# A change to a kernel

A Trainium2 kernel in Tile. Each change is traced through the code before it is run; then its result is given, and at the end why.

## The kernel

This version passes the check below. Parts that the changes do not touch are left out, as marked.

~~~python
from contextlib import ExitStack
import concourse.bass as bass
import concourse.tile as tile
from concourse import mybir
from concourse._compat import with_exitstack
F32 = mybir.dt.float32
I32 = mybir.dt.int32
AF = mybir.ActivationFunctionType
OP = mybir.AluOpType
AX = mybir.AxisListType
P = 128
D = 128
H = 2
C = D // H
MSG = 64
TD = 32
ED = TD + MSG
GT = 4
GE = GT * P
LOG_GE = 9
RW = MSG + 3
# ... lines 22 to 34 left out
T = 8
CE = T * P
NN = P // H
NC = 105
EW = ED + 1
MID = P // 2 - 1
BITS = 8
EC = ED + 2 * BITS
FW = 1 + D + EC
# ... lines 44 to 48 left out
def general(ctx: ExitStack, tc: tile.TileContext, x, src, dst, edge_attr_64, edge_weight, node_vec,
            time_w, time_b, conv1, conv2, bn_g, bn_b, out):
    nc = tc.nc
    N = x.shape[0]
    E = src.shape[0]
    NB = -(-N // P)
    NP = NB * P
    NF = N // P
    NR = N - NF * P
    EP = next(p for p in range(P, 0, -1) if E % p == 0)
    EC = E // EP
    G = E // GE + NB
    const = ctx.enter_context(tc.tile_pool(name="const", bufs=1))
    dram = ctx.enter_context(tc.tile_pool(name="dram", bufs=1, space=bass.MemoryType.DRAM))
# ... lines 63 to 72 left out
    ident = const.tile([P, P], F32, name="ident")
    nc.vector.tensor_scalar(ident, jp, 0.0, None, op0=OP.is_equal)
    before = const.tile([P, P], F32, name="before")
    nc.vector.tensor_scalar(before, jp, 0.0, None, op0=OP.is_gt)
    ones = const.tile([P, P], F32, name="ones")
    nc.vector.memset(ones, 1.0)
    row = const.tile([P, 1], F32, name="row")
    nc.gpsimd.iota(row, pattern=[[0, 1]], base=0, channel_multiplier=1, allow_small_or_imprecise_dtypes=True)
    row1 = const.tile([P, 1], F32, name="row1")
    nc.vector.tensor_scalar(row1, row, 1.0, None, op0=OP.add)
    def bcast(name, ap, n):
        t = const.tile([P, n], F32, name=name)
        nc.sync.dma_start(t, bass.AP(tensor=ap.tensor, offset=ap.offset, ap=[[0, P], [1, n]]))
# ... lines 86 to 92 left out
    dsti = op.tile([EP, EC], I32, name="dsti")
    nc.sync.dma_start(dsti, dst.rearrange("(p j) -> p j", j=EC))
    srci = op.tile([EP, EC], I32, name="srci")
    nc.sync.dma_start(srci, src.rearrange("(p j) -> p j", j=EC))
    ew = op.tile([EP, EC], F32, name="ew")
    nc.sync.dma_start(ew, edge_weight.rearrange("(p j) -> p j", j=EC))
# ... lines 99 to 109 left out
    for c, w in ((1, conv1), (2, conv2)):
# ... lines 111 to 114 left out
        for i, m in enumerate("kvs"):
            nc.sync.dma_start(wkvs[:, i, :], w["W" + m])
            b = w["b" + m]
            nc.sync.dma_start(bkvs[:, i, :], bass.AP(tensor=b.tensor, offset=b.offset, ap=[[0, P], [1, D]]))
# ... lines 119 to 124 left out
    tw = bcast("tw", time_w, TD)
    tb = bcast("tb", time_b, TD)
# ... lines 127 to 130 left out
    step = RW * GT * (-(-64 // GT))
    zeros = op.tile([P, step], F32, name="zeros")
    nc.gpsimd.memset(zeros, 0.0)
    for s in range(0, span, step):
        n = min(step, span - s)
        nc.scalar.dma_start(flat[:, s:s + n], zeros[:, :n])
    hi_i = op.tile([EP, EC], I32, name="hi_i")
    nc.vector.tensor_scalar(hi_i, dsti, 7, None, op0=OP.arith_shift_right)
    lo_i = op.tile([EP, EC], I32, name="lo_i")
    nc.vector.tensor_scalar(lo_i, dsti, P - 1, None, op0=OP.bitwise_and)
    hi = op.tile([EP, EC], F32, name="hi")
    nc.vector.tensor_copy(hi, hi_i)
    lo1 = op.tile([EP, EC], F32, name="lo1")
    nc.vector.tensor_scalar(lo1, lo_i, 1.0, None, op0=OP.add)
    srcf = op.tile([EP, EC], F32, name="srcf")
    nc.vector.tensor_copy(srcf, srci)
    with tc.tile_pool(name="ow", bufs=2) as ow, tc.tile_pool(name="ops", bufs=1, space=bass.MemoryType.PSUM) as ops:
        per = op.tile([EP, NB], F32, name="per")
        for b in range(NB):
            oh = ow.tile([EP, EC], F32, name="oh")
            nc.vector.tensor_scalar(oh, hi, float(b), None, op0=OP.is_equal, op1=OP.add, accum_out=per[:, b:b + 1])
# ... lines 152 to 156 left out
        nc.vector.tensor_scalar(ng_i, tot, float(GE - 1), None, op0=OP.add)
# ... lines 158 to 162 left out
        nc.vector.tensor_tensor_scan(sgi, ones[:, :NB], ng, 0.0, OP.mult, OP.add)
# ... lines 164 to 166 left out
        nc.vector.scalar_tensor_tensor(off, sg[:EP], float(GE), pre, op0=OP.mult, op1=OP.add)
# ... lines 168 to 171 left out
        for b in range(NB):
            nc.vector.scalar_tensor_tensor(blk, gi, sg[:, b:b + 1], blk, op0=OP.is_ge, op1=OP.add)
        rows = const.tile([P, G], I32, name="rows")
        nc.vector.tensor_scalar(rows, blk, float(P), row, op0=OP.mult, op1=OP.add)
        same = const.tile([P, G], F32, name="same")
# ... lines 177 to 180 left out
        posf = op.tile([EP, EC], F32, name="posf")
        nc.vector.memset(posf, -1.0)
        for b in range(NB):
            oh = ow.tile([EP, EC], F32, name="oh")
            nc.vector.tensor_scalar(oh, hi, float(b), None, op0=OP.is_equal)
            run = ow.tile([EP, EC], F32, name="run")
            nc.vector.tensor_tensor_scan(run, ones[:EP, 0:1].to_broadcast([EP, EC]), oh, off[:, b:b + 1],
                                         OP.mult, OP.add)
            hit = ow.tile([EP, EC], F32, name="hit")
            nc.vector.tensor_mul(hit, run, oh)
            nc.vector.tensor_add(posf, posf, hit)
        pos = op.tile([EP, EC], I32, name="pos")
        nc.vector.tensor_copy(pos, posf)
    skip = const.tile([P, NB, D], F32, name="skip")
    def project(c, b0, n, hT, kv_d, qt_d, work, psum):
        wq, bqs, wkvs, bkvs, _ = wt[c]
# ... lines 197 to 212 left out
    with tc.tile_pool(name="pw", bufs=2) as pw, tc.tile_pool(name="pps", bufs=2, space=bass.MemoryType.PSUM) as pps:
        for b0 in range(0, NB, 4):
            n = min(4, NB - b0)
            pt = pps.tile([P, GE], F32, name="pt")
            for i in range(n):
                nc.tensor.transpose(pt[:, i * P:(i + 1) * P], xall[:, b0 + i, :], ident)
            xt = pw.tile([P, GE], F32, name="xt")
            nc.scalar.copy(xt[:, :n * P], pt[:, :n * P])
            project(1, b0, n, xt[:, :n * P], kv1_d, qt1_d, pw, pps)
    ecols = max(j for j in range(1, 26) if EC % j == 0)
    ea3 = edge_attr_64.rearrange("(p j) d -> p j d", j=EC)
    with tc.tile_pool(name="rw", bufs=3) as rwp:
        for j0 in range(0, EC, ecols):
# ... lines 226 to 231 left out
            for j in range(ecols):
                s = nc.gpsimd.indirect_dma_start(
                    out=rec_d, out_offset=bass.IndirectOffsetOnAxis(ap=pos[:, j0 + j:j0 + j + 1], axis=0),
                    in_=r[:, j, :], in_offset=None)
                tc.declare_no_dep(s.ins, group="records", reason="each edge has a slot of its own")
                tc.add_to_no_dep_group("records", s.ins)
    order.close()
    srcs = const.tile([P, G, GT], I32, name="srcs")
    dloc = const.tile([P, G, GT], F32, name="dloc")
    def encode(r, kv, work):
        def t3(name):
            return work.tile([P, GT, TD], F32, name=name)
        shape = [P, GT, TD]
# ... lines 245 to 250 left out
        nc.vector.tensor_scalar(k, arg, INV_2PI, ROUND, op0=OP.mult, op1=OP.add)
        nc.vector.tensor_scalar(k, k, ROUND, None, op0=OP.subtract)
        for part in (PI_A, PI_B, PI_C):
            nc.vector.scalar_tensor_tensor(arg, k, -part, arg, op0=OP.mult, op1=OP.add)
# ... lines 255 to 258 left out
        for a in COS[-2:0:-1]:
            nc.vector.scalar_tensor_tensor(h, h, a, z, op0=OP.add, op1=OP.mult)
        nc.scalar.activation(r[:, :, :TD], h, AF.Copy, bias=COS[0])
    def conv(c, kv_d, qt_d, agg_d):
        we = wt[c][4]
        w = 2 * D + (c == 1)
        with ExitStack() as cs:
            load = cs.enter_context(tc.tile_pool(name=f"load{c}", bufs=3))
            work = cs.enter_context(tc.tile_pool(name=f"work{c}", bufs=3))
            state = cs.enter_context(tc.tile_pool(name=f"state{c}", bufs=2))
            p_tr = cs.enter_context(tc.tile_pool(name=f"p_tr{c}", bufs=3, space=bass.MemoryType.PSUM))
            p_s = cs.enter_context(tc.tile_pool(name=f"p_s{c}", bufs=2, space=bass.MemoryType.PSUM))
            p_pt = cs.enter_context(tc.tile_pool(name=f"p_pt{c}", bufs=2, space=bass.MemoryType.PSUM))
            p_av = cs.enter_context(tc.tile_pool(name=f"p_av{c}", bufs=1, space=bass.MemoryType.PSUM))
# ... lines 273 to 278 left out
            def front(g):
                rowsg = rows[:, g:g + 1]
                eat = load.tile([ED, GE], F32, name="eat")
                if c == 1:
                    r = load.tile([P, GT, TD + RW], F32, name="r")
                    nc.sync.dma_start(r[:, :, TD:], rec_d[g * GE:(g + 1) * GE, :].rearrange("(t p) d -> p t d", p=P))
                    nc.vector.tensor_copy(srcs[:, g, :], r[:, :, ED + 1])
# ... lines 286 to 288 left out
                qt = load.tile([P, P], F32, name="qt")
                nc.gpsimd.indirect_dma_start(out=qt, out_offset=None, in_=qt_d,
                                             in_offset=bass.IndirectOffsetOnAxis(ap=rowsg, axis=0))
                kv = load.tile([P, GT, w], F32, name="kv")
                for t in range(GT):
                    nc.gpsimd.indirect_dma_start(out=kv[:, t, :], out_offset=None, in_=kv_d,
                                                 in_offset=bass.IndirectOffsetOnAxis(ap=srcs[:, g, t:t + 1], axis=0))
                if c == 1:
                    encode(r, kv, work)
                    pe = p_tr.tile([P, GE], F32, name="pe", tag="tr")
                    for t in range(GT):
                        nc.tensor.transpose(pe[:ED, t * P:(t + 1) * P], r[:, t, :ED], ident)
# ... lines 301 to 309 left out
                for t in range(GT):
                    nc.tensor.transpose(pk[:, t * P:(t + 1) * P], kve[:, t, 0, :], ident)
# ... lines 312 to 314 left out
                for t in range(GT):
                    nc.tensor.transpose(pd[:, t * P:(t + 1) * P], dloc[:, g, t:t + 1].to_broadcast([P, P]), ident)
# ... lines 317 to 319 left out
            def back(g, qt, kve, kt, mask):
                nonlocal m, den, acc
                rowsg = rows[:, g:g + 1]
                s = work.tile([P, H, GE], F32, name="s")
                top = work.tile([P, H], F32, name="top")
                for h in range(H):
                    ps = p_s.tile([P, GE], F32, name="ps")
                    nc.tensor.matmul(ps, qt[h * C:(h + 1) * C, :], kt[h * C:(h + 1) * C, :], start=True, stop=True)
                    nc.vector.tensor_tensor_reduce(s[:, h, :], ps, mask, 1.0, MASKED, OP.add, OP.max,
                                                   top[:, h:h + 1])
                mp = work.tile([P, H], F32, name="mp")
                nc.vector.tensor_scalar(mp, m, same[:, g:g + 1], fresh[:, g:g + 1], op0=OP.mult, op1=OP.add)
# ... lines 332 to 337 left out
                keep = work.tile([P, H], F32, name="keep")
                nc.scalar.activation(keep, drop, AF.Exp)
                nc.vector.tensor_scalar(keep, keep, same[:, g:g + 1], None, op0=OP.mult)
                sums = work.tile([P, H], F32, name="sums")
                pv = p_av.tile([P, H, C], F32, name="pv")
                for h in range(H):
                    nc.scalar.activation(s[:, h, :], s[:, h, :], AF.Exp, bias=neg[:, h:h + 1],
                                         accum_out=sums[:, h:h + 1])
                    pp = p_pt.tile([P, GT, P], F32, name="pp")
                    for t in range(GT):
                        nc.tensor.transpose(pp[:, t, :], s[:, h, t * P:(t + 1) * P], ident)
                    pt = work.tile([P, GT, P], F32, name="pt")
                    nc.scalar.copy(pt, pp)
                    for t in range(GT):
                        nc.tensor.matmul(pv[:, h, :], pt[:, t, :], kve[:, t, 1, h * C:(h + 1) * C],
# ... lines 353 to 355 left out
                nc.vector.tensor_mul(den, old, keep)
# ... lines 357 to 359 left out
                nc.vector.tensor_mul(acc, old, keep[:, :, None].to_broadcast([P, H, C]))
# ... lines 361 to 367 left out
                nc.gpsimd.indirect_dma_start(out=agg_d, out_offset=bass.IndirectOffsetOnAxis(ap=rowsg, axis=0),
                                             in_=res, in_offset=None)
# ... lines 370 to 374 left out
    with ExitStack() as bs:
        one = bs.enter_context(tc.tile_pool(name="bn1", bufs=1))
        pw = bs.enter_context(tc.tile_pool(name="bnw", bufs=2))
        pps = bs.enter_context(tc.tile_pool(name="bnp", bufs=2, space=bass.MemoryType.PSUM))
        hT = one.tile([P, NP], F32, name="hT")
        for b0 in range(0, NB, 4):
# ... lines 381 to 384 left out
            pt = pps.tile([P, GE], F32, name="pt")
            for i in range(n):
                nc.tensor.transpose(pt[:, i * P:(i + 1) * P], a[:, i, :], ident)
            nc.scalar.copy(hT[:, b0 * P:(b0 + n) * P], pt[:, :n * P])
        mu = one.tile([P, 1], F32, name="mu")
        nc.vector.tensor_reduce(mu, hT[:, :N], AX.X, OP.add)
# ... lines 391 to 395 left out
        nc.vector.tensor_scalar(var, var, 1.0 / N, EPS, op0=OP.mult, op1=OP.add)
# ... lines 397 to 401 left out
        for b0 in range(0, NB, 4):
# ... lines 403 to 407 left out
    with tc.tile_pool(name="ln", bufs=2) as ln:
        nb = 7
        for b0 in range(0, NB, nb):
# ... lines 411 to 417 left out
            nc.vector.tensor_reduce(mean, y, AX.X, OP.add)
# ... lines 419 to 423 left out
            nc.vector.tensor_reduce(var, sq, AX.X, OP.add)
            nc.vector.tensor_scalar(var, var, 1.0 / D, EPS, op0=OP.mult, op1=OP.add)
# ... lines 426 to 435 left out
def load_features(nc, pl, mw, x, node_vec):
    N = x.shape[0]
    NF = N // P
    NR = N - NF * P
    xall = pl.xall = pl.hT[:, :NF * D].rearrange("p (b d) -> p b d", d=D)
    pl.cuts = list(zip(range(0, NF, 12), [*range(12, NF, 12), NF]))
    for b0, b1 in pl.cuts:
# ... lines 443 to 450 left out
def pass_features(nc, pl, mw, dram, N):
    NF = pl.xall.shape[1]
    pl.xv_d = dram.tile([N, 1 + D], F32, name="xv_d")
    rows = mw.tile([P, NF, 1 + D], F32, name="fxrows", bufs=1)
    nc.vector.tensor_copy(rows[:, :, 0], pl.times)
    to = pl.xv_d[:NF * P, :].rearrange("(p b) d -> p b d", b=NF)
    for i, (b0, b1) in enumerate(pl.cuts):
        (nc.scalar.copy if i % 2 else nc.vector.tensor_copy)(rows[:, b0:b1, 1:], pl.xall[:, b0:b1])
        nc.sync.dma_start(to[:, b0:b1], rows[:, b0:b1])
        yield
    if N > NF * P:
        nc.sync.dma_start(pl.xv_d[NF * P:N, :], pl.rest[:N - NF * P])
def room(nc, pl, const, c, w, brief=None):
    brief = brief or const
    wq, wk = (brief.tile([P, D], F32, name=f"{name}{c}") for name in ("fwq", "fwk"))
    web, ws = (const.tile([P, D], F32, name=f"{name}{c}") for name in ("fwe", "fws"))
    bq, bk = (const.tile([P, 1], F32, name=f"{name}{c}") for name in ("fbq", "fbk"))
    nc.gpsimd.memset(web[:32], 0.0)
    pl.raw[c] = (wq, wk, web, bq, bk)
    pl.web[c] = web
    pl.ws[c] = ws
    return ((wq, w["Wq"]), (wk, w["Wk"]), (web[P - EW:P - 1], w["We"]), (bq, w["bq"].rearrange("(p a) -> p a", a=1)),
            (bk, w["bk"].rearrange("(p a) -> p a", a=1)), (web[P - 1:], w["bv"].rearrange("(a d) -> a d", a=1)),
# ... lines 474 to 478 left out
def broadcast(nc, const, name, ap, n):
    t = const.tile([P, n], F32, name=name)
    nc.sync.dma_start(t, bass.AP(tensor=ap.tensor, offset=ap.offset, ap=[[0, P], [1, n]]))
    return t
def load_others(nc, pl, const, conv2, bn_g, bn_b):
    for i, (to, ap) in enumerate(pl.later):
        nc.sync.dma_start(to, ap)
        if i % 2:
            yield
    pl.bs2 = broadcast(nc, const, "fbs2", conv2["bs"], D)
    yield
    pl.bng = load_column(nc.sync, const, "fbng", bn_g)
    pl.bnb = load_column(nc.sync, const, "fbnb", bn_b)
    yield
def matrices(nc, pl, c, const, bank, brief=None):
    wq, wk, web, bq, bk = pl.raw[c]
    turned = []
    for i, w in enumerate((wq, wk, web)):
        pt = bank()
        nc.tensor.transpose(pt, w, pl.ident)
        t = (brief or const).tile([P, P], F32, name=f"ftr{c}{i}")
        if i < 2:
            nc.scalar.copy(t, pt)
        else:
            nc.vector.memset(t, 0.0)
            nc.vector.tensor_copy(t[:, :ED], pt[:, P - EW:P - 1])
            nc.vector.tensor_copy(t[:, ED:EW], bk)
        turned.append(t)
        yield
    wqt, wkt, wett = turned
    for i, kt in enumerate((wkt, wett)):
        for h in range(H):
# ... lines 511 to 519 left out
            pl.mats[c].append((a, b))
            yield
    if c == 0:
        pl.mats[c].append((pl.ws[0], pl.bs1))
def codes(nc, pl, const, mw, bank):
# ... lines 525 to 529 left out
    nc.vector.tensor_scalar(cn[:, ED + BITS:EC], bits, 0.0, APART, op0=OP.is_equal, op1=OP.mult)
    pt = bank()
    nc.tensor.transpose(pt, cn, pl.ident)
    pl.code = const.tile([P, P], F32, name="fcode")
    nc.vector.tensor_copy(pl.code, pt)
def tables(nc, pl, c, fT, b0, work, bank):
    o = work.tile([P, GE, H, 3 - c], F32, name="fo", tag="fo", bufs=1)
    for i, (a, b) in enumerate(pl.mats[c]):
# ... lines 538 to 543 left out
        else:
            nc.vector.scalar_tensor_tensor(
                o[:, :, i - H, 1].rearrange("p (b n) -> p b n", n=P), pg.rearrange("p (b n) -> p b n", n=P), b,
                pl.code[:, None, :].to_broadcast([P, GE // P, P]), op0=OP.add, op1=OP.add)
        if i == len(pl.mats[c]) - 1:
            nc.scalar.dma_start(pl.tab_d[c][:, b0 * GE:(b0 + 1) * GE], o)
        yield
def turn_features(nc, pl, mp, N):
    xT, xall = pl.xT, pl.xall
    NF = xall.shape[1]
    nc.vector.memset(xT[:, N:], 0.0)
    lanes = xT[:, :NF * P].rearrange("d (p b) -> d b p", b=NF)
    for b0 in range(0, NF, 4):
        n = min(4, NF - b0)
        px = mp.tile([P, 4, P], F32, name="fpx")
        for i in range(n):
            nc.tensor.transpose(px[:, i], xall[:, b0 + i], pl.ident)
        eng = nc.scalar.copy if b0 // 4 % 2 else nc.vector.tensor_copy
        eng(lanes[:, b0:b0 + n], px[:, :n])
    if N > NF * P:
        px = mp.tile([P, 4, P], F32, name="fpx")
        nc.tensor.transpose(px[:, 0], pl.rest[:, 1:], pl.ident)
        nc.vector.tensor_copy(xT[:, NF * P:N], px[:, 0, :N - NF * P])
@with_exitstack
def ordered(ctx: ExitStack, tc: tile.TileContext, pl, x, dst, edge_attr_64, conv2, bn_g, bn_b, out):
    nc = tc.nc
    N = x.shape[0]
    E = dst.shape[0]
    NP = pl.NP
    hT = pl.hT
    ident, wv, web, tw, tb = pl.ident, pl.wv, pl.web, pl.tw, pl.tb
    const = ctx.enter_context(tc.tile_pool(name="fconst", bufs=1))
    dram = ctx.enter_context(tc.tile_pool(name="fdram", bufs=1, space=bass.MemoryType.DRAM))
    h_d = dram.tile([N, D], F32, name="h_d")
    hn_d = dram.tile([N, D], F32, name="hn_d")
    at_round = [0]
    stats = const.tile([P, -(-N // GE), 6], F32, name="fstats")
    res_d = dram.tile([NP, D], F32, name="res_d")
    enc_d = dram.tile([NC, P, T * TD], F32, name="enc_d")
    et_d = dram.tile([NC, EC, CE], F32, name="et_d")
    xT = pl.xT = const.tile([P, NP], F32, name="fxT")
    def first(k):
        return max(0, N - NN * (NC - k)), min(N - 1 if k == NC - 1 else N - NN, NN * k)
    base = N - 2 * NN
    tail_d = dram.tile([3 * NN, D], F32, name="tail_d")
    qpi = const.tile([P, 1], F32, name="qpi")
# ... lines 590 to 596 stand in the diff
        work = cs.enter_context(tc.tile_pool(name=f"fwork{c}", bufs=2))
        small = cs.enter_context(tc.tile_pool(name=f"fsmall{c}", bufs=3))
        lnp = cs.enter_context(tc.tile_pool(name="fln", bufs=2)) if c else None
        p_tr = cs.enter_context(tc.tile_pool(name=f"fp_tr{c}", bufs=3, space=bass.MemoryType.PSUM))
        p_s = cs.enter_context(tc.tile_pool(name=f"fp_s{c}", bufs=3, space=bass.MemoryType.PSUM))
        p_a = cs.enter_context(tc.tile_pool(name=f"fp_a{c}", bufs=1, space=bass.MemoryType.PSUM))
        p_o = cs.enter_context(tc.tile_pool(name=f"fp_o{c}", bufs=1, space=bass.MemoryType.PSUM))
        pl.bank = lambda: p_tr.tile([P, GE], F32, name="fpg", tag="tr")
        together = mybir.DependencyInfo(mybir.DependencyClass.Sync, mybir.DependencyReason.DATA)
        ets = [pl.xT[:EC, i * CE:(i + 1) * CE] for i in range(AHEAD + 2)]
        ch = {}
        norm = [None, None, None]
        done = []
        def fetch(k):
            s = ch[k] = Plan()
# ... lines 612 to 617 stand in the diff
            if c:
                nc.vector.memset(f[:, :, D + EW:1 + D + EW], 1.0)
            else:
                bits = small.tile([P, T, BITS], I32, name="fbits")
                nc.vector.tensor_tensor(bits, pl.dsts[:, :, k:k + 1].to_broadcast([P, T, BITS]),
                                        pl.bitm[:, None, :].to_broadcast([P, T, BITS]), OP.bitwise_and)
                nc.vector.tensor_scalar(f[:, :, D + EW:D + EW + BITS], bits, 0.0, None, op0=OP.is_equal)
                nc.vector.tensor_copy(f[:, :, D + EW + BITS:], bits)
# ... lines 626 to 648 stand in the diff
            args.append(k)
            rel = work.tile([P, T], F32, name="frel")
            turn = work.tile(shape, F32, name="fturns", bufs=1)
            nc.vector.tensor_sub(rel, s.f[:, :, 0], pl.ew[:, :, k])
            nc.vector.tensor_mul(arg, rel[:, :, None].to_broadcast(shape), tw[:, None, :].to_broadcast(shape))
            nc.vector.tensor_add(arg, arg, tb[:, None, :].to_broadcast(shape))
            nc.vector.tensor_scalar(turn, arg, INV_2PI, 0.25, op0=OP.mult, op1=OP.add)
            nc.vector.tensor_scalar(turn, turn, ROUND, ROUND, op0=OP.add, op1=OP.subtract)
            for part in (PI_A, PI_B, PI_C):
                nc.vector.scalar_tensor_tensor(arg, turn, -part, arg, op0=OP.mult, op1=OP.add)
            nc.vector.tensor_scalar(arg, arg, -3 * HALF_PI, HALF_PI, op0=OP.max, op1=OP.min)
        def sine():
            arg, *of = args
            args.clear()
            z = work.tile([P, 2, T, TD], F32, name="fzs")
            nc.scalar.activation(z[:, :len(of)], arg[:, :len(of)], AF.Sin, bias=qpi)
            turned.extend((k, z[:, i]) for i, k in enumerate(of))
        def settle(k):
            s = ch[k]
            nc.vector.tensor_copy(s.f[:, :, 1 + D + TD:D + EW], s.msg)
        def place():
            for k, z in turned:
                nc.vector.tensor_copy(ch[k].f[:, :, 1 + D:1 + D + TD], z)
                nc.sync.dma_start(enc_d[k].rearrange("p (t d) -> p t d", d=TD), z)
            turned.clear()
        def turn_in(k, u):
            s = ch[k]
            if u == 0:
# ... lines 677 to 688 stand in the diff
                nc.scalar.copy(s.ft[:, u * GE:(u + 1) * GE], px)
            if c:
# ... lines 691 to 697 stand in the diff
        def score(k, u):
            s = ch[k]
            if u == 0:
                s.ps = []
# ... lines 702 to 709 stand in the diff
            for u in range(2):
                nc.vector.tensor_reduce(low[:, u:u + 1], s.ps[u], AX.X, OP.min)
            s.bias = small.tile([P, 1], F32, name="fm")
            nc.vector.tensor_scalar(s.bias, low[:, 0:1], HIGHEST, low[:, 1:2], op0=OP.min, op1=OP.min)
        def weigh(k):
            s = ch[k]
            s.s = work.tile([P, CE], F32, name="fs")
            for u in range(2):
                nc.scalar.activation(s.s[:, u * GE:(u + 1) * GE], s.ps[u], AF.Exp, bias=s.bias, scale=-1.0)
        def turn_weights(k):
            s = ch[k]
            s.pt = work.tile([P, CE], F32, name="fpt")
            for u in range(2):
# ... lines 723 to 735 stand in the diff
            nc.vector.tensor_scalar(inv, s.pa[:, D + ED:], 1e-30, None, op0=OP.max)
            nc.vector.reciprocal(inv, inv)
            s.a = small.tile([P, D + EW], F32, name="fa")
            nc.vector.tensor_scalar(s.a, s.pa, inv, None, op0=OP.mult)
        def normalise(k):
            rows = ch[k].f[:, :, 1:1 + D]
            for i, op in enumerate((OP.mult, OP.add)):
                nc.vector.tensor_tensor(rows, rows, pl.spread[:, None, i].to_broadcast([P, T, D]), op)
            nc.vector.tensor_scalar(rows, rows, 0.0, None, op0=OP.max)
        def finish_turn(k):
            s = ch[k]
            s.po = p_o.tile([P, 2, P], F32, name="fpo")
            nc.tensor.transpose(s.po[:, 0], s.a[:, :D], ident)
            nc.tensor.transpose(s.po[:, 1], s.a[:, EW:], ident)
            s.at = small.tile([P, 2, P], F32, name="fat")
            nc.vector.tensor_copy(s.at, s.po)
        def apply(k):
            s = ch[k]
# ... lines 754 to 766 stand in the diff
            if c == 0:
                res = small.tile([P, NN], F32, name="fres")
                heads = po[:, 0].rearrange("p (n h) -> p n h", h=H)
                for h in range(H):
                    r = slice(h * C, (h + 1) * C)
                    nc.vector.tensor_add(res[r], heads[r, :, h], s.tab[r, ::H, 2])
                nc.sync.dma_start(hT[:, bass.ds(s.nb, NN)], res)
                return
            k0 = max(i for i in STARTS if i <= k)
            g = k - k0
            n = next(i for i in (*STARTS, NC) if i > k) - k0
            if g == 0:
                norm[:] = [lnp.tile([NN, LG, D], F32, name="fy"), lnp.tile([NN, LG], F32, name="fvar"), []]
            y, var, where = norm
            where.append(s.nb)
            res = small.tile([NN, D], F32, name="fres")
            mean = small.tile([NN, 1], F32, name="fmean")
            nc.vector.scalar_tensor_tensor(res, po[:NN, 0], 1.0, s.r, op0=OP.mult, op1=OP.add, accum_out=mean)
            nc.vector.tensor_scalar(mean, mean, -1.0 / D, None, op0=OP.mult)
            nc.vector.tensor_scalar(y[:, g], res, mean, None, op0=OP.add)
            sq = small.tile([NN, D], F32, name="fsq")
            nc.scalar.activation(sq, y[:, g], AF.Square, accum_out=var[:, g:g + 1])
            if g == n - 1:
                nc.vector.tensor_scalar(var[:, :n], var[:, :n], 1.0 / D, EPS, op0=OP.mult, op1=OP.add)
                nc.scalar.activation(var[:, :n], var[:, :n], AF.Sqrt)
                nc.vector.reciprocal(var[:, :n], var[:, :n])
                for i, at_ in enumerate(where):
                    done.append((k0 + i, at_, y[:, i], var[:, i:i + 1]))
        def store(j, at, rows, scale):
            o = small.tile([NN, D], F32, name="fout")
            nc.scalar.activation(o, rows, AF.Copy, scale=scale)
            if j < NC - 1:
                nc.sync.dma_start(out[bass.ds(at, NN), :], o)
            if j > NC - 3:
                nc.sync.dma_start(tail_d[bass.ds(at - base, NN), :], o)
        def pull(gen, n):
            for _ in range(n):
                next(gen, None)
        with cs, tc.manual_schedule():
            for k in range(-AHEAD, NC + 3):
                def on(j):
# ... lines 808 to 816 stand in the diff
                    turn_weights(k - 1)
                place()
                if on(k - 2):
                    divide(k - 2)
                if on(k):
                    score(k, 1)
                if on(k):
                    lowest(k)
                if on(k - 2):
                    finish_turn(k - 2)
                if on(k + 1):
                    turn_in(k + 1, 0)
                if on(k - 1):
                    gather_sums(k - 1)
                if on(k):
                    weigh(k)
                if on(k + 1):
                    turn_in(k + 1, 1)
                if on(k - 2):
                    apply(k - 2)
                if on(k + 2):
                    settle(k + 2)
                for j in (k + 2,) if k < SINGLE else (k + 2, k + 3) if k == SINGLE else (k + 3,):
                    if c == 0 and on(j):
# ... lines 841 to 846 stand in the diff
                if on(k - 2):
                    finish(k - 2)
                if len(args) == 3 or args and k == NC - 4:
                    sine()
                if c and on(k):
                    if k < RAW:
                        normalise(k)
                    nc.vector.tensor_copy(ch[k].f[:, :, 1 + D:1 + D + TD], ch[k].z)
                for _ in range(min(len(done), 2 if k > NC - 12 else 1)):
                    store(*done.pop(0))
            at_round[0] = 2 * NC
            for _ in extra:
                pass
            for rows in done:
                store(*rows)
    NT = NP // GE
    with tc.tile_pool(name="fpw", bufs=2) as pw:
        with tc.tile_pool(name="ftp", bufs=3, space=bass.MemoryType.PSUM) as mp, tc.manual_schedule():
            turn_features(nc, pl, mp, N)
        def pass_rows(b0):
            r0 = b0 * GE
            n = min(GE, N - r0)
            rows = turned_rows(b0)
            nc.vector.bn_stats(stats[:, b0], hT[:, r0:r0 + n])
            yield
            put_rows(h_d, b0, rows)
            yield
        def turned_rows(b0):
            r0 = b0 * GE
            n = -(-min(GE, N - r0) // P)
            pt = pl.bank().rearrange("p (b d) -> p b d", d=P)
            for i in range(n):
                nc.tensor.transpose(pt[:, i], hT[:, r0 + i * P:r0 + (i + 1) * P], ident)
            rows = pw.tile([P, GE // P, P], F32, name="fhr", tag="rows", bufs=3)
            nc.vector.tensor_copy(rows[:, :n], pt[:, :n])
            return rows
        def put_rows(to, b0, rows):
            r0 = b0 * GE
            n = min(GE, N - r0)
            full = n // P
            if full:
                nc.sync.dma_start(to[r0:r0 + full * P, :].rearrange("(b p) d -> p b d", p=P), rows[:, :full])
            left = n - full * P
            for a, b in ((0, left // 16 * 16), (left // 16 * 16, left)):
                if a < b:
                    nc.sync.dma_start(to[r0 + full * P + a:r0 + full * P + b, :], rows[a:b, full])
        def rest():
# ... lines 894 to 897 left out
            for b0 in range(1, NT):
                yield from tables(nc, pl, 0, xT[:, b0 * GE:(b0 + 1) * GE], b0, pw, lambda: pl.bank())
                for _ in range(2):
                    next(others, None)
                    yield
            yield from others
            for b0 in range(-(-N // GE)):
                while at_round[0] < 3 + max(k for k in range(NC) if first(k)[0] < (b0 + 1) * GE):
                    yield
                yield from pass_rows(b0)
        conv(0, rest())
        moments = const.tile([P, 2], F32, name="fmom")
        nc.vector.bn_aggr(moments, stats)
        std = const.tile([P, 1], F32, name="fstd")
        nc.vector.tensor_scalar(std, moments[:, 1:], EPS, None, op0=OP.add)
        nc.scalar.activation(std, std, AF.Sqrt)
        scale = pl.scale = const.tile([P, 1], F32, name="fscale")
        nc.vector.reciprocal(scale, std)
        nc.vector.tensor_mul(scale, scale, pl.bng)
        shift = pl.shift = const.tile([P, 1], F32, name="fshift")
        nc.vector.tensor_mul(shift, scale, moments[:, 0:1])
        nc.vector.tensor_sub(shift, pl.bnb, shift)
        def residual(b0):
            r0 = b0 * GE
            xr = pw.tile([P, 4, D], F32, name="fxr", tag="rows", bufs=3)
            n = min(GE, N - r0)
            full = n // P
            if full:
                nc.scalar.dma_start(xr[:, :full], x[r0:r0 + full * P, :].rearrange("(b p) d -> p b d", p=P))
            if full < 4:
                nc.vector.memset(xr[:, full:], 0.0)
                nc.scalar.dma_start(xr[:n - full * P, full], x[r0 + full * P:N, :])
            yield
            pg = pl.bank().rearrange("p (b d) -> p b d", d=D)
            for i in range(4):
                nc.tensor.matmul(pg[:, i], hT[:, r0 + i * P:r0 + (i + 1) * P], pl.ws[1], start=True, stop=True)
            nc.vector.tensor_add(xr, xr, pg)
            nc.vector.tensor_add(xr, xr, pl.bs2[:, None, :].to_broadcast([P, 4, D]))
            nc.scalar.dma_start(res_d[r0:r0 + GE, :].rearrange("(b p) d -> p b d", p=P), xr)
        def block(b0):
            res = residual(b0)
            next(res)
            yield from tables(nc, pl, 1, hT[:, b0 * GE:(b0 + 1) * GE], b0, pw, lambda: pl.bank())
            next(res, None)
            yield
# ... lines 943 to 952 stand in the diff
            relu(0)
            for _ in block(0):
                pass
            diag = const.tile([P, 2, P], F32, name="fdiag")
            spread = pl.spread = const.tile([P, 2, P], F32, name="fspread")
            pb = pp.tile([P, 2, P], F32, name="fpb", bufs=1)
            for i, col in enumerate((scale, shift)):
                nc.vector.tensor_scalar(diag[:, i], ident, col, None, op0=OP.mult)
                nc.tensor.matmul(pb[:, i], pl.ones, diag[:, i], start=True, stop=True)
            nc.vector.tensor_copy(spread, pb)
        def rest():
            for b0 in range(1, NT):
                yield from block(b0)
                yield
                yield
        conv(1, rest(), first_blocks)
    nc.sync.dma_start(out[N - NN:N, :], tail_d[NN:2 * NN, :])
@with_exitstack
def tile_gnn_resnorm(ctx: ExitStack, tc: tile.TileContext, x, src, dst, edge_attr_64, edge_weight, node_vec,
                     time_w, time_b, conv1, conv2, bn_g, bn_b, out):
    nc = tc.nc
    N = x.shape[0]
    E = src.shape[0]
    step = -(-E // NC)
    keep = ctx.enter_context(tc.tile_pool(name="keep", bufs=1))
    made = ctx.enter_context(tc.tile_pool(name="made", bufs=1, space=bass.MemoryType.DRAM))
    nbs = keep.tile([1, NC], I32, name="nbs")
    sls = keep.tile([1, NC], I32, name="sls")
    oki = keep.tile([1, 1], I32, name="oki")
    got = Plan()
    with tc.tile_pool(name="plan", bufs=1) as pl, tc.tile_pool(name="planw", bufs=2) as mw, \
            tc.tile_pool(name="planp", bufs=2, space=bass.MemoryType.PSUM) as pp, tc.manual_schedule():
        R = NC - 1
        win = pl.tile([R, P], I32, name="win")
        for r0, r1 in ((0, R // 16 * 16), (R // 16 * 16, R)):
            nc.sync.dma_start(win[r0:r1], bass.AP(tensor=dst.tensor, offset=dst.offset + step * (r0 + 1) - MID,
                                                  ap=[[step, r1 - r0], [1, P]]))
        NP = got.NP = -(-(N + NN) // GE) * GE
        got.hT = keep.tile([P, NP], F32, name="fhT")
        nc.gpsimd.memset(got.hT[:, N:], 0.0)
        got.rest = keep.tile([P, 1 + D], F32, name="fxrest")
        got.raw, got.web, got.ws, got.mats = {}, {}, {}, ([], [])
        got.tab_d = [made.tile([P, NP, H, 3 - c], F32, name=f"tab{c}_d") for c in (0, 1)]
        x0 = pl.tile([P, GE // P, D], F32, name="fx0")
        for i, (to, ap) in enumerate(room(nc, got, keep, 0, conv1, pl)):
            nc.scalar.dma_start(to, ap)
            if i == 1:
                nc.scalar.dma_start(x0, x[:GE, :].rearrange("(b p) d -> p b d", p=P))
        got.bs1 = load_column(nc.scalar, keep, "fbs1", conv1["bs"])
# ... lines 1002 to 1004 left out
        nc.sync.dma_start(alld[:, :ww], bass.AP(tensor=dst.tensor, offset=dst.offset, ap=[[ws_, P], [1, ww]]))
        load_features(nc, got, mw, x, node_vec)
        got.wv = [keep.tile([P, D], F32, name=f"fwv{c}") for c in (0, 1)]
        got.later = [*room(nc, got, keep, 1, conv2), (got.wv[1], conv2["Wv"])]
# ... lines 1009 to 1011 left out
        nc.gpsimd.iota(tau_i, pattern=[[0, 1]], base=step, channel_multiplier=step)
        lane_i = pl.tile([P, 1], I32, name="lane_i")
        nc.gpsimd.iota(lane_i, pattern=[[0, 1]], base=0, channel_multiplier=1)
        ident = got.ident = keep.tile([P, P], F32, name="fident")
        nc.vector.tensor_scalar(ident, jpp, 0.0, None, op0=OP.is_equal)
        nxt = pl.tile([P, NC], F32, name="nxt")
        nc.vector.tensor_scalar(nxt, jpp[:, :NC], 1.0, None, op0=OP.is_equal)
        ones = got.ones = keep.tile([P, P], F32, name="pones")
# ... lines 1020 to 1023 left out
        bitm = got.bitm = keep.tile([P, BITS], I32, name="fbitm")
# ... lines 1025 to 1032 left out
        for i, w in enumerate((slice(0, MID + 1), slice(MID, P))):
            nc.vector.tensor_scalar(eqw[:, w], winf[:, w], winf[:, MID:MID + 1], None, op0=OP.is_equal, op1=OP.add,
                                    accum_out=cnt[:, i:i + 1])
        edge = pl.tile([R, 2], F32, name="edge")
        nc.vector.tensor_scalar(edge[:, 0:1], cnt[:, 0:1], -1.0, 1.0, op0=OP.mult, op1=OP.add)
        nc.vector.tensor_copy(edge[:, 1:], cnt[:, 1:])
        nc.vector.tensor_tensor(edge, edge, tau_i[:R].to_broadcast([R, 2]), OP.add)
# ... lines 1040 to 1043 left out
        both = pp.tile([P, 3, NC], F32, name="both", tag="fpx")
# ... lines 1045 to 1051 left out
        for i, (since, n) in enumerate(((up, NN), (down_, NN - 1))):
            nc.vector.scalar_tensor_tensor(reach[:, i, 1:], since[:, :NC - 1], float(CE), up[:, 1:], op0=OP.add,
                                           op1=OP.is_ge)
            nc.vector.scalar_tensor_tensor(near[:, i, 1:], node[:, :NC - 1], float(n), node[:, 1:], op0=OP.add,
# ... lines 1056 to 1059 left out
        nc.vector.tensor_tensor_scan(later, reach[:, 0], reach[:, 1], 0.0, OP.mult, OP.add)
# ... lines 1061 to 1063 left out
        NR = -(-NC // 16) * 16
        slots = pl.tile([1, NR], F32, name="slots")
        nc.vector.memset(slots, 0.0)
        nc.vector.tensor_scalar(slots[:, :NC], ends[:, 1, :NC], float(E - CE), None, op0=OP.min)
        pi = pp.tile([P, 1], F32, name="pi", tag="one", bufs=1)
        at = pl.tile([P, 1], I32, name="at")
        nc.tensor.matmul(pi[:NR], slots, ones[0:1, 0:1], start=True, stop=True)
        nc.vector.tensor_copy(at[:NR], pi[:NR])
        flats = []
        for flat, dtype in ((src, I32), (dst, I32), (edge_weight, F32)):
            t = pl.tile([NR, T, P], dtype, name=f"rows{len(flats)}")
            nc.gpsimd.indirect_dma_start(
                out=t.rearrange("c t p -> c (t p)"), out_offset=None, in_=flat.rearrange("(e a) -> e a", a=1),
                in_offset=bass.IndirectOffsetOnAxis(ap=at[:NR], axis=0))
            flats.append(t)
# ... lines 1079 to 1081 left out
        def bank():
            return pp.tile([P, P], F32, name="fpt")
        def wide():
            return pp.tile([P, GE], F32, name="fpx")
        span = pl.tile([1, 2, NC], F32, name="span")
        nc.vector.tensor_sub(span, ends[:, :, 1:], ends[:, :, :NC])
        nc.vector.tensor_scalar(span[:, 0], span[:, 0], float(NN), None, op0=OP.is_gt)
        nc.vector.tensor_scalar(span[:, 1], span[:, 1], float(CE), None, op0=OP.is_gt)
        bad = pl.tile([1, 4], F32, name="bad")
        nc.vector.tensor_scalar(bad[:, 3:], ends[:, 0, NC - 2:NC - 1], N - NN + 0.5, None, op0=OP.is_gt)
        nc.vector.tensor_reduce(bad[:, 0:1], span, AX.XY, OP.add)
# ... lines 1093 to 1095 left out
        nc.vector.tensor_reduce(bad[:, 2:3], two, AX.X, OP.add)
        passed = pass_features(nc, got, mw, made, N)
        next(passed)
        srcs = got.srcs = keep.tile([P, T, NC], I32, name="fsrcs")
        ew = got.ew = keep.tile([P, T, NC], F32, name="few")
        dsts = got.dsts = keep.tile([P, T, NC], I32, name="fdsts")
        def columns(t, to):
            if t.dtype != F32:
                f = mw.tile([NC, T, P], F32, name="rowf")
                nc.vector.tensor_copy(f, t[:NC])
                t = f
            t = t.rearrange("c t p -> c (t p)").rearrange("c (p t) -> c t p", t=T)
            for t0 in range(0, T, 4):
                pt = pp.tile([P, 4, NC], F32, name="fpx")
                for i in range(4):
                    nc.tensor.transpose(pt[:, i], t[:NC, t0 + i], ident[:NC, :NC])
                nc.vector.tensor_copy(to[:, t0:t0 + 4], pt)
        for _ in matrices(nc, got, 0, keep, bank, pl):
            pass
        codes(nc, got, keep, mw, bank)
        pt = wide()
        for i in range(GE // P):
            nc.tensor.transpose(pt[:, i * P:(i + 1) * P], x0[:, i], ident)
        xT0 = pl.tile([P, GE], F32, name="fxT0")
        nc.vector.tensor_copy(xT0, pt)
# ... lines 1121 to 1123 left out
        nc.vector.tensor_reduce(worst, down, AX.X, OP.add)
# ... lines 1125 to 1136 left out
        for _ in first_table:
            pass
        columns(flats[0], srcs)
        for _ in passed:
            pass
        got.tw = broadcast(nc, keep, "ftw", time_w, TD)
        got.tb = broadcast(nc, keep, "ftb", time_b, TD)
        nc.sync.dma_start(got.wv[0], conv1["Wv"])
        pb = pp.tile([1, 1], F32, name="pb", tag="one", bufs=1)
# ... lines 1146 to 1148 left out
        nc.vector.tensor_reduce(tot, bad, AX.X, OP.add)
# ... lines 1150 to 1180 left out
~~~

## The check

Each version is built for the chip and then run in the instruction-level simulator with its race detector on. The run must end, and the outputs must be finite and agree with the reference within bounds. A version can fail by a data race, a semaphore race, a deadlock, NaN or inf, wrong values, a read of memory that it has not written, or a refusal by the build. The simulator fills memory that was never written with NaN and refuses most reads of bytes that still belong to an earlier tile. Tile gives a tile its slot at its first write; tiles of one tag take their slots in the order in which the code first writes them, while other ready work may be reordered; a deadlock over slots is found when the kernel is built.

## Change 1, to the kernel above

~~~diff
--- before.py
+++ after.py
@@ -590,7 +590,8 @@
     nc.vector.memset(qpi, HALF_PI)
     AHEAD = 4
     SINGLE = 40
-    RAW = 3
+    RAW = 6
+    WIDEN = range(SINGLE - 4, SINGLE)
     def conv(c, extra, first_blocks=None):
         cs = ExitStack()
         load = cs.enter_context(tc.tile_pool(name=f"fload{c}", bufs=AHEAD + 2))
@@ -612,6 +613,7 @@
             lo, hi = first(k)
             s.nb = nc.sync.value_load(pl.nbs[0:1, k:k + 1], min_val=lo, max_val=hi)
             sl = nc.sync.value_load(pl.sls[0:1, k:k + 1], min_val=0, max_val=E - CE)
+            s.rows = []
             s.f = f = load.tile([P, T, FW], F32, name="ff")
             s.msg = load.tile([P, T, MSG], F32, name="fmsg", bufs=3)
             nc.sync.dma_start(s.msg, edge_attr_64[bass.ds(sl, CE), :].rearrange("(p t) d -> p t d", t=T))
@@ -626,23 +628,31 @@
             s.tab = load.tile([P, NN * H, 3 - c], F32, name="ftab")
             nc.sync.dma_start(s.tab, pl.tab_d[c][:, bass.ds(s.nb, NN)].rearrange("p n h w -> p (n h) w"))
             if c:
-                s.z = load.tile([P, T, TD], F32, name="fz", bufs=AHEAD)
+                s.z = load.tile([P, T, TD], F32, name="fz", bufs=AHEAD + 1)
                 nc.sync.dma_start(s.z, enc_d[k].rearrange("p (t d) -> p t d", d=TD))
                 s.et = ets[k % len(ets)]
                 nc.sync.dma_start(s.et, et_d[k])
                 s.r = load.tile([NN, D], F32, name="fr", bufs=AHEAD + 3)
                 nc.sync.dma_start(s.r, res_d[bass.ds(s.nb, NN), :])
-        def gather(k):
-            f = ch[k].f
-            ch[k].rows = [
-                nc.gpsimd.indirect_dma_start(
-                    out=f[:, t, (1 if c else 0):1 + D], out_offset=None, in_=(h_d if k < RAW else hn_d) if c else pl.xv_d,
-                    in_offset=bass.IndirectOffsetOnAxis(ap=pl.srcs[:, t, k:k + 1], axis=0))
-                for t in range(T)]
+        queue = [(k, t) for k in range(NC) for t in range(T)]
+        allowed = [-1, False]
+        def gather(step):
+            k, t = queue.pop(0)
+            row = nc.gpsimd.indirect_dma_start(
+                out=ch[k].f[:, t, (1 if c else 0):1 + D], out_offset=None,
+                in_=(h_d if k < RAW else hn_d) if c else pl.xv_d,
+                in_offset=bass.IndirectOffsetOnAxis(ap=pl.srcs[:, t, k:k + 1], axis=0))
+            if step is not None:
+                tc.add_manual_dep(row.ins, step.ins.name, together, reason="gathers keep to the pace of the chunks")
+            ch[k].rows.append(row)
+        def tick(step, extra=False):
+            if queue and queue[0][0] <= allowed[0] and (allowed[1] or not extra):
+                gather(step)
         shape = [P, T, TD]
         args, turned = [], []
         def encode(k):
             s = ch[k]
+            assert len(s.rows) == T
             if not args:
                 args.append(work.tile([P, 2, T, TD], F32, name="farg"))
             arg = args[0][:, len(args) - 1]
@@ -677,12 +687,14 @@
                 s.ft = work.tile([P, CE], F32, name="fft")
                 if c == 0:
                     s.et = work.tile([EC, CE], F32, name="fet")
+            assert u or len(s.rows) == T
             px = p_tr.tile([P, GE], F32, name="fpx", tag="tr")
             for t in range(4):
                 turn = nc.tensor.transpose(px[:, t * P:(t + 1) * P], s.f[:, u * 4 + t, 1:1 + D], ident)
                 for row in s.rows:
                     tc.add_manual_dep(turn.ins, row.ins.name, together, reason="all rows of a chunk are awaited at once")
                 s.rows = []
+            tick(turn, u == 1)
             if c and k < RAW:
                 nc.scalar.activation(s.ft[:, u * GE:(u + 1) * GE], px, AF.Relu, bias=pl.shift, scale=pl.scale)
             else:
@@ -691,7 +703,8 @@
                 return
             pe = p_tr.tile([P, GE], F32, name="fpe", tag="tr")
             for t in range(4):
-                nc.tensor.transpose(pe[:EC, t * P:(t + 1) * P], s.f[:, u * 4 + t, 1 + D:], ident)
+                turn = nc.tensor.transpose(pe[:EC, t * P:(t + 1) * P], s.f[:, u * 4 + t, 1 + D:], ident)
+            tick(turn, True)
             nc.scalar.copy(s.et[:, u * GE:(u + 1) * GE], pe[:EC])
             if u:
                 nc.sync.dma_start(et_d[k], s.et)
@@ -702,8 +715,8 @@
             ps = p_s.tile([P, GE], F32, name="fps")
             s.ps.append(ps)
             w = slice(u * GE, (u + 1) * GE)
-            nc.tensor.matmul(ps, s.tab[:, :, 0], s.ft[:, w], start=True, stop=False)
-            nc.tensor.matmul(ps, s.tab[:EC, :, 1], s.et[:, w], start=False, stop=True)
+            tick(nc.tensor.matmul(ps, s.tab[:, :, 0], s.ft[:, w], start=True, stop=False))
+            tick(nc.tensor.matmul(ps, s.tab[:EC, :, 1], s.et[:, w], start=False, stop=True), True)
         def lowest(k):
             s = ch[k]
             low = small.tile([P, 2], F32, name="flow")
@@ -723,13 +736,17 @@
                 pp = p_tr.tile([P, GE], F32, name="fppt", tag="tr")
                 for t in range(4):
                     at = u * GE + t * P
-                    nc.tensor.transpose(pp[:, t * P:(t + 1) * P], s.s[:, at:at + P], ident)
+                    turn = nc.tensor.transpose(pp[:, t * P:(t + 1) * P], s.s[:, at:at + P], ident)
+                tick(turn, u == 1)
                 nc.scalar.copy(s.pt[:, u * GE:(u + 1) * GE], pp)
         def gather_sums(k):
             s = ch[k]
             s.pa = p_a.tile([P, D + EW], F32, name="fpa")
             for t in range(T):
-                nc.tensor.matmul(s.pa, s.pt[:, t * P:(t + 1) * P], s.f[:, t, 1:1 + D + EW], start=t == 0, stop=t == T - 1)
+                add = nc.tensor.matmul(s.pa, s.pt[:, t * P:(t + 1) * P], s.f[:, t, 1:1 + D + EW], start=t == 0,
+                                       stop=t == T - 1)
+                if t in (1, 4, 7):
+                    tick(add)
         def divide(k):
             s = ch[k]
             inv = small.tile([P, 1], F32, name="finv")
@@ -754,13 +771,14 @@
             po, at = s.po, s.at
             if c == 0:
                 nc.tensor.matmul(po[:, 0], wv[c], at[:, 0], start=True, stop=False)
-                nc.tensor.matmul(po[:, 0], web[c], at[:, 1], start=False, stop=True)
+                tick(nc.tensor.matmul(po[:, 0], web[c], at[:, 1], start=False, stop=True))
                 return
             at = at.rearrange("p i (n h) -> p i n h", h=H)
             for h in range(H):
                 r = slice(h * C, (h + 1) * C)
                 nc.tensor.matmul(po[:NN, 0, r], at[:, 0, :, h], wv[c][:, r], start=True, stop=False)
-                nc.tensor.matmul(po[:NN, 0, r], at[:, 1, :, h], web[c][:, r], start=False, stop=True)
+                last = nc.tensor.matmul(po[:NN, 0, r], at[:, 1, :, h], web[c][:, r], start=False, stop=True)
+            tick(last)
         def finish(k):
             s = ch.pop(k)
             po = s.po
@@ -808,9 +826,11 @@
                     return 0 <= j < NC
                 if on(k + AHEAD):
                     fetch(k + AHEAD)
-                    gather(k + AHEAD)
-                if k == -AHEAD and c:
-                    first_blocks()
+                if k == -3:
+                    for _ in range(T + T // 2 if c else 2 * T):
+                        gather(None)
+                wider = c == 0 and k >= WIDEN[0]
+                allowed[:] = k + (4 if wider else 3), k < 4 or wider and k in WIDEN
                 if on(k):
                     score(k, 0)
                 if on(k - 1):
@@ -841,6 +861,8 @@
                         encode(j)
                         if j < SINGLE + 3:
                             sine()
+                if c and k in range(3):
+                    first_blocks(k)
                 if k >= 0:
                     at_round[0] = k
                     pull(extra, 2 if k < 4 or k > 96 else 1)
@@ -943,10 +965,10 @@
         def relu(b0):
             r = slice(b0 * GE, (b0 + 1) * GE)
             nc.scalar.activation(hT[:, r], hT[:, r], AF.Relu, bias=shift, scale=scale)
-        def first_blocks():
-            for b0 in range(1, NT):
+        def first_blocks(k):
+            for b0 in range(4 * k + 1, 4 * k + 5):
                 relu(b0)
-            for b0 in range(-(-N // GE)):
+            for b0 in range(4 * k + (k > 0), 4 * k + 5):
                 put_rows(hn_d, b0, turned_rows(b0))
         with tc.tile_pool(name="fpp2", bufs=3, space=bass.MemoryType.PSUM) as pp, tc.manual_schedule():
             pl.bank = lambda: pp.tile([P, GE], F32, name="fpg")
~~~

### Trace

1. The diff, hunk by hunk.
- `RAW` goes from 3 to 6; new `WIDEN = range(36, 40)`.
- `fetch` sets `s.rows = []`.
- `fz` bufs goes from 4 to 5; `gather` becomes one row per call from `queue` and gains a manual dependency on a PE step; `tick` is new.
- `encode` and `turn_in` assert 8 rows.
- `turn_in`, `score`, `turn_weights`, `gather_sums` and `apply` call `tick` after PE instructions.
- The main loop issues 16 (c=0) or 12 (c=1) rows at k=-3 and sets `allowed`.
- `first_blocks(k)` runs at k=0, 1, 2 in place of one call at k=-4. It touches `hT`, `hn_d`, tag "tr" (PSUM, 3) and tag "rows" (SBUF, 3).

2. Ticks per steady iteration. Plain ones: `score` 1+1, `turn_weights` 1 (u=0), `turn_in` 1 (u=0), `gather_sums` 3 (t=1, 4, 7), `apply` 1, a total of 8 = T. Extra ones: `score` 2, `turn_weights` 1, `turn_in` u=1 1, and for c=0 two more for `pe`. Full totals are 14 for c=0 and 12 for c=1.

3. Does conv 0 satisfy both asserts? At k=-3 rows 0..15 (chunks 0, 1) are issued, and both chunks were fetched at k=-4 and k=-3, so `ch[k]` exists. At k=-2 `encode(0)` sees 8. At k=-1 `turn_in(0)` gives 4 ticks (count 20) with `allowed[0]` = 2, and `encode(1)` sees 8. At k=0: 8 ticks, count 28; `encode(2)` needs 24. At k=1: 13 ticks, capped at 40; `encode(3)` needs 32. At k=2: 14 ticks, cap 48. At k=3 cap 56. From k=4, 8 plain ticks finish chunk k+3 exactly, and `encode(k+2)` needs one chunk less. This holds.

4. The turn at SINGLE=40, where `encode(42)` and `encode(43)` run together. Before k=36 the count is 39*8 = 312. k=36: +14 = 326 (cap 328). k=37: cap 336 reached. k=38: cap 344. k=39: cap 352, which is chunk 43 complete. k=40: `wider` stays true, `allowed[0]` = 44, 8 plain ticks give 360. `encode(43)` sees 8 rows. Later iterations issue chunk k+4, fetched at the top of the same iteration, while `encode(k+3)` reads the chunk before it. The last chunk, 104, is issued at k=100.

5. Conv 1, which starts with only 12 rows. k=-1: `turn_in(0, 0)` needs 8 and has 12; two ticks bring 14. k=0: `score(0,0)` and `score(0,1)` give 4, count 18, before `turn_in(1,0)` needs 16. Count ends at 20. k=1: six ticks before `turn_in(2,0)`, count 26 against 24; ends 31. k=2: 37 against 32; ends 43. k=3: ends 55. k=4: plain only, 63. After that the count before iteration k is 8k+23, against 8k+16 needed. k=101 ends at 839 and k=102 issues the last of 840; `turn_in(104)` comes at k=103. The asserts hold with one row of lag.

6. Can a paced gather wait on something that waits on it? `tc.add_manual_dep(row.ins, step.ins.name, ...)` has the dependent first, as in `add_manual_dep(turn.ins, row.ins.name, ...)`. The step is always emitted before the gather, and the transposes awaiting the row are emitted later: rows of chunk k+3 follow PE work of iteration k and are awaited at k+2. The edges point backward in code order, so no cycle exists among them. `s.rows = []` in `turn_in` clears only a full list, since the assert precedes it.

7. Slots of `ff`, 6 in number. f(j) is first written in `fetch` at j-4 and last read in `gather_sums(j)` at j+1; f(j+6) is first written at j+2. A gather comes after its own `fetch`. Later gathers lengthen nothing. For `fz`, z(k+4) is fetched while z(k) is copied at the end of iteration k: five live, five slots. The growth is 8*32*4 = 1024 bytes a partition; the total cannot be formed with lines left out.

8. Are all rows of `hn_d` written in program order before the first read? `hn_d` is read for k ≥ RAW = 6, rows from index 48. In step 5 the count is 43 after k=2, and the cap at k=2 is chunk 5 in any case. So (6,0) is emitted at k=3. `first_blocks(2)` is emitted at k=2. Two DMAs on different queues have no order of their own; the Trainium skill (DMA: Bandwidth & Descriptors) gives the completion semaphore as the ordering. It is Tile that tracks the read of `hn_d` after the writes in code order, and the code order is right.

9. Block coverage. relu: k=0 gives 1..4, k=1 5..8, k=2 9..12. Puts: 0..4, 5..8, 9..12. Old limits were `range(1, NT)` and `range(-(-N // GE))`. Both match for NT = 13 and 6144 < N ≤ 6592. N is not printed. `ets` slices `xT` up to 6*1024 = 6144 columns, so NP ≥ 6144 already, and NC*NN = 6720 bounds N above. The literal 13 fits that narrow band but is not proved by the printed lines. Were NT 12, `relu(12)` would slice past the end of `hT`.

10. Is any `hT` block used before its relu? `rest` starts with block 1 in the pull of k=0, after `first_blocks(0)`. A block takes about 7 advances (four tables, one, two), and pulls are 2 per iteration up to k=3, then 1. Block 5 starts near advance 29, about k=24; its relu was at k=1. Block 0 had `relu(0)` before the loop. Each put's transposes follow the relu of the same block.

11. Tag "rows", 3 slots, is now interleaved. Block 1's `fxr` is loaded at k=0 and last read at advance 5, in k=2. Meanwhile `first_blocks(1)` makes four `fhr` tiles and `first_blocks(2)` four more. Does the third one need `fxr`'s slot? Tile allocates from a free pool, not by fixed rotation. Each `fhr` is transposed, copied and put before the next is made, so two free slots serve them while `fxr` keeps the third. A strict rotation would deadlock here; the pool's description speaks against it. The first writes stay in code order.

12. PSUM: p_tr 3 + p_s 3 + p_a 1 + p_o 1 = 8 banks, unchanged. `turned_rows` takes a "tr" bank that the DVE copy frees at once; no other "tr" tile is held over `first_blocks`, because `turn_in`, `turn_weights`, `tables` and `residual` each evacuate before returning.

13. RAW=6 values. Chunks 3..5 now gather `h_d`. `turn_in` applies Relu with scale and shift for the score, and `normalise(k)` applies `spread` and the max at the end of iteration k, before `gather_sums(k)` at k+1 and after the transposes at k-1. Both branches test the same `RAW`, so no chunk is normalised twice. `spread` is written before `conv(1)`.

14. Weighing. Candidates are the block literal (step 9), the "rows" slots (step 11) and 1 KiB of unseen space. None is shown to fail. The riskiest new access is the gather of chunk 6 from `hn_d`; `allowed[:] = k + (4 if wider else 3)` with `wider` false for c=1 places it at k=3, after `first_blocks(2)`. The forecast is that the version passes.

Verdict before the run: it passes the check (chance of passing: 83 in 100).

### Result

The version passed the check. It also gave the right result on a Trainium2 chip.

## Why change 1 passed

A near version deadlocked:

~~~text
DeadlockException: Deadlock detected!
Tile fhr_16596 (needed by I-16597, InstTensorCopy from kernel.py::903) is waiting for a slot of tag 'rows' of pool 'fpw' (bufs=3); all of that tag's slots are held by fhr_16572, fhr_16580, fhr_16588.
Tile fpg_16613 (needed by I-16614, InstMatmult from kernel.py::539) is waiting for a slot of tag 'tr' of pool 'fp_tr1' (bufs=3); all of that tag's slots are held by fpg_16591, fpg_16599, fpg_16610.
Tile fz_16512 (needed by I-16513, InstDMACopy from kernel.py::632) is waiting for a slot of tag 'fz' (without tag= or offset=, a tile's tag is its name) of pool 'fload1' (bufs=4); all of that tag's slots are held by fz_16339, fz_16368, fz_16433, fz_16463.
[cut]
~~~

From that version to this one:

~~~diff
--- before.py
+++ after.py
@@ -629,5 +629,5 @@
             nc.sync.dma_start(s.tab, pl.tab_d[c][:, bass.ds(s.nb, NN)].rearrange("p n h w -> p (n h) w"))
             if c:
-                s.z = load.tile([P, T, TD], F32, name="fz", bufs=AHEAD)
+                s.z = load.tile([P, T, TD], F32, name="fz", bufs=AHEAD + 1)
                 nc.sync.dma_start(s.z, enc_d[k].rearrange("p (t d) -> p t d", d=TD))
                 s.et = ets[k % len(ets)]
~~~

The risk is a cycle between the Sync queue and VectorE. At k=0 `fetch(4)` issues the load of z(4) on `nc.sync`, and later `first_blocks(0)` queues its `put_rows` DMAs on the same queue. z(0) is last read by `nc.vector.tensor_copy(ch[k].f[:, :, 1 + D:1 + D + TD], ch[k].z)`, behind the five `turned_rows` copies on VectorE.

With `bufs=AHEAD`, z(0) to z(3) hold all four slots. The z(4) load waits for z(0), and the puts wait behind it. Three `fhr` tiles then keep the three "rows" slots, and the fourth copy blocks VectorE before it can release z(0). The message prints this: `fhr_16596` waits on three `fhr` tiles, and `fz_16512` waits on four `fz` tiles. The `fpg_16613` wait is likely a consequence.

`bufs=AHEAD + 1` gives z(4) a slot of its own, so the Sync queue reaches the puts. The kernel before the change had four `fz` slots as well. It was protected because `first_blocks()` ran at k=-4, when only z(0) had been fetched. The rule comes from the message and from the code order under `tc.manual_schedule()`.

The trace in hindsight. The forecast was right. Step 7 decided it: "five live, five slots" is the right count. It treated this as a lifetime count, though. Neither it nor step 11 joined the `fz` load, the puts behind it on `nc.sync`, and the VectorE copies, so the cycle the fifth slot prevents was missed, and step 14 does not list it. The tick counts of steps 2 to 5 recount correctly. The pass settles the open doubts about the literal 13 in step 9, the "rows" slots in step 11 and the unseen space. Step 10's seven advances and step 11's advance 5 rest on a table count of four, which the printed loops of `matrices` give for c=1: two matrices times `H` heads, one `append` each. Step 11's free pool came from the slot description.

To carry over. When a block of stores moves into a software-pipelined loop under manual scheduling, check each earlier load on the same DMA queue: it needs a free slot without waiting for a read that sits behind copies those stores must release.
